# A change to a kernel

A Trainium2 kernel in Tile for eight cores. Each change is traced through the code before it is run; then its result is given, and at the end why.

## The reference

~~~python
import numpy as np
import jax
import jax.numpy as jnp
def _softmax(x, axis=-1):
    return jax.nn.softmax(x, axis=axis)
def _gelu(x):
    return jax.nn.gelu(x, approximate=True)
def _silu(x):
    return jax.nn.silu(x)
def _sigmoid(x):
    return jax.nn.sigmoid(x)
def _layernorm(x, axis=-1, eps=1e-05):
    m = jnp.mean(x, axis=axis, keepdims=True)
    v = jnp.var(x, axis=axis, keepdims=True)
    return (x - m) / jnp.sqrt(v + eps)
def _scatter_add(tgt, idx, src, axis=0):
    return tgt.at[idx].add(src)
def _segment_sum(src, seg, n):
    return jax.ops.segment_sum(src, seg, n)
kernel_name = 'mk_adj_seq_d1_adj_r2_ac45ef'
def setup_float32(seed: int=0):
    np.random.seed(seed)
    _w = jnp.asarray
    def _rec_inputs():
        import jax
        import jax.numpy as jnp
        _gk = jax.random.key(0)
        x = -0.0005207 + 1.001 * jax.random.normal(jax.random.fold_in(_gk, 1), (8, 2048, 128), jnp.float32)
        _w = (1.0 + jnp.arange(2048, dtype=jnp.float32)) ** (-0.5)
        _w = _w / _w.mean()
        _pij = jnp.clip(0.000976562 * _w[:, None] * _w[None, :], 0.0, 1.0)
        _a = jax.random.uniform(jax.random.fold_in(_gk, 2), (8, 2048, 2048)) < _pij
        _a = jnp.logical_or(_a, jnp.eye(2048, dtype=bool))
        _af = _a.astype(jnp.float32)
        _af = _af * jax.random.uniform(jax.random.fold_in(_gk, 3), (8, 2048, 2048), jnp.float32, 0.05, 1)
        adj = _af
        return (x, adj)
    x, adj = _rec_inputs()
    def _L0_gnn_setup():
        import jax, jax.numpy as jnp
        import numpy as np
        ALPHA = 0.2
        key = jax.random.key(0)
        ks = jax.random.split(key, 6)
        B, N, F_IN, F_OUT = (4, 2048, 128, 128)
        return {'input': jax.random.normal(ks[0], (B, N, F_IN), dtype=jnp.float32), 'adj': jax.random.uniform(ks[1], (B, N, N), dtype=jnp.float32), 'W': jax.random.normal(ks[2], (F_IN, F_OUT), dtype=jnp.float32) * (np.sqrt(2.0) / np.sqrt(F_IN)), 'a1': jax.random.normal(ks[3], (F_OUT, 1), dtype=jnp.float32) * 0.1, 'a2': jax.random.normal(ks[4], (F_OUT, 1), dtype=jnp.float32) * 0.1, 'bias': jax.random.normal(ks[5], (N, F_OUT), dtype=jnp.float32) * 0.02}
    _L0_gnn_all = _L0_gnn_setup()
    _L0_gnn_in = {k: v for k, v in _L0_gnn_all.items() if k in ('W', 'a1', 'a2', 'bias')}
    del _L0_gnn_all
    return {'x': x, 'adj': adj, 'L0_gnn_W': _L0_gnn_in['W'], 'L0_gnn_a1': _L0_gnn_in['a1'], 'L0_gnn_a2': _L0_gnn_in['a2'], 'L0_gnn_bias': _L0_gnn_in['bias']}
def reference_float32(x, adj, L0_gnn_W, L0_gnn_a1, L0_gnn_a2, L0_gnn_bias):
    import jax
    import jax.numpy as jnp
    def _L0_gnn_ref(input, adj, W, a1, a2, bias):
        import jax, jax.numpy as jnp
        import numpy as np
        ALPHA = 0.2
        h = jnp.einsum('bnf,fo->bno', input, W)
        f1 = h @ a1
        f2 = h @ a2
        e = f1 + jnp.swapaxes(f2, 1, 2)
        e = jnp.where(e >= 0, e, ALPHA * e)
        attention = jax.nn.softmax(adj * e, axis=1)
        h_prime = jnp.einsum('bij,bjo->bio', attention, h) + bias[None, :, :]
        return h_prime + input
    x = _L0_gnn_ref(x, adj, L0_gnn_W, L0_gnn_a1, L0_gnn_a2, L0_gnn_bias)
    return x
_drawn_inputs = setup_float32
def setup_float32(seed=0):
    import zlib
    import numpy as np
    out = dict(_drawn_inputs(seed))
    spreads = {}
    factors = {'L0_gnn_a1': 3.197, 'L0_gnn_a2': 2.793, 'L0_gnn_bias': 2.837}
    for name, (base, spread) in spreads.items():
        noise = np.random.default_rng([zlib.crc32(name.encode()), seed]).standard_normal(out[name].shape)
        drawn = base * np.exp(spread * noise) if base else spread * noise
        out[name] = jnp.asarray(drawn.astype(out[name].dtype))
    for name, factor in factors.items():
        out[name] = (out[name] * factor).astype(out[name].dtype)
    return out
def setup_inputs():
    return {k: jnp.asarray(v).astype(jnp.bfloat16) for k, v in setup_float32(0).items()}
def reference(**inputs):
    out = reference_float32(**{k: v.astype(jnp.float32) for k, v in inputs.items()})
    return jax.tree.map(lambda v: v.astype(jnp.bfloat16), out)
~~~

## The kernel

This version passes the check below.

~~~python
from contextlib import ExitStack
from concourse import mybir, bass
from concourse.masks import make_identity
from concourse.replica_groups import get_cc_xor_peer_info
B, N, F = 8, 2048, 128
P = 128
NT = N // P
NC, CW = 4, 512
BF = mybir.dt.bfloat16
FH = mybir.dt.float16
F32 = mybir.dt.float32
ACT = mybir.ActivationFunctionType
ALU = mybir.AluOpType
AX = mybir.AxisListType
ET = mybir.EngineType
KIND = "RRRRTTTTTTTTTTTT"
ADD = "DMPDMMMPPPDMPDPP"
XHAT = "AAAAAAAADDADDDDD"
ORDER = ("u0 u1 u2 t1 p0 u4 u6 u8 p1 u5 p2 t3 u3 r0 r1 p3 u7 p4 r2 u14 r3 p5 u9 r4 p6 "
         "u11 p7 r5 p8 r6 u12 u10 p9 r7 p10 r8 u15 p11 p12 r9 u13 r10 p13 p14 r11 r12 r13 p15 r14 r15")
POOL = "m1 a2 m4 a2 m5 a8 m6 a8 a7 a7 a9 m11 a9 a12 a14 a12 a15 a14 a15"
GATE = [-1, -1, -1, 0, 1, 3, 3, 4, 5, 7, 8, 8, 8, 8]
BIAS_AFTER = 8
UBUFS = 7
Z_LO, Z_HI, F_MAX = 1e-25, 1e25, 200.0
def input_shard_spec():
    return {
        "x": (("core_a", "core_b", "hbm"), None, None),
        "adj": (("core_a", "core_b", "hbm"), None, None),
    }
def safe_y(nc, epool, wpool, spool, yps, ops, adj_sb, KIND, col, block, xT, xj, wsp, f2, ident, take_y):
    H = N // 2
    f1 = [epool.tile([P, H], F32, name=f"f1f{h}", tag="u") for h in range(2)]
    for c in range(4):
        ps = yps.tile([P, 512], F32, name="f1g", tag=f"y{c}")
        for h in range(2):
            nc.tensor.matmul(ps[:], lhsT=wsp[:, 0, h:h + 1].to_broadcast([P, P]), rhs=xT[:, 512 * c:512 * c + 512],
                             start=(h == 0), stop=(h == 1))
        nc.vector.tensor_copy(out=f1[c // 2][:, 512 * (c % 2):512 * (c % 2) + 512], in_=ps[:])
    y = [yps.tile([P, 512], F32, name=f"yf{c}", tag=f"y{c}") for c in range(4)]
    for jt in range(NT):
        j = col[jt]
        m = spool.tile([P, 4], F32, name="m")
        z = spool.tile([P, 4], F32, name="zf")
        s, Pt = [], wpool.tile([P, N], BF, name="Pf", tag="Pt", bufs=4)
        for h in range(2):
            e = epool.tile([P, H], F32, name="ef", tag="u")
            nc.vector.tensor_scalar(out=e[:], in0=f1[h][:], scalar1=f2[:, j:j + 1], scalar2=None, op0=ALU.add)
            nc.vector.scalar_tensor_tensor(out=e[:], in0=e[:], scalar=0.2, in1=e[:], op0=ALU.mult, op1=ALU.max)
            if KIND[jt] == "T":
                a = adj_sb[jt][:, H * h:H * h + H]
            else:
                ps = ops.tile([P, H], BF, name="aTf", tag="o3")
                for t in range(8):
                    nc.tensor.transpose(ps[:, t * P:(t + 1) * P], block(jt, 8 * h + t), ident[:])
                a = ps[:]
            nc.vector.tensor_tensor(out=e[:], in0=a, in1=e[:], op=ALU.mult)
            nc.vector.tensor_reduce(out=m[:, h:h + 1], in_=e[:], axis=AX.X, op=ALU.max)
            s.append(e)
        nc.vector.tensor_tensor(out=m[:, 2:3], in0=m[:, 0:1], in1=m[:, 1:2], op=ALU.max)
        nc.vector.tensor_scalar(out=m[:, 3:4], in0=m[:, 2:3], scalar1=-1.0, scalar2=None, op0=ALU.mult)
        for h in range(2):
            nc.scalar.activation(out=Pt[:, H * h:H * h + H], in_=s[h][:], func=ACT.Exp, bias=m[:, 3:4], accum_out=z[:, h:h + 1])
        nc.vector.tensor_tensor(out=z[:, 2:3], in0=z[:, 0:1], in1=z[:, 1:2], op=ALU.add)
        nc.vector.reciprocal(out=z[:, 3:4], in_=z[:, 2:3])
        xh = spool.tile([P, F], BF, name="xf", tag="xh")
        nc.vector.tensor_scalar(out=xh[:], in0=xj[:, j, :], scalar1=z[:, 3:4], scalar2=None, op0=ALU.mult)
        for c in range(4):
            nc.tensor.matmul(y[c][:], lhsT=xh[:], rhs=Pt[:, 512 * c:512 * c + 512], start=(jt == 0), stop=(jt == NT - 1))
    for c in range(4):
        take_y(c, y)
def kernel(tc, ins, outs):
    nc = tc.nc
    x, adj = ins["x"], ins["adj"]
    W, a1, a2, bias = ins["L0_gnn_W"], ins["L0_gnn_a1"], ins["L0_gnn_a2"], ins["L0_gnn_bias"]
    out = outs[0]
    with ExitStack() as stack:
        cpool = stack.enter_context(tc.sbuf_pool(name="const", bufs=1))
        epool = stack.enter_context(tc.sbuf_pool(name="ework", bufs=UBUFS))
        wpool = stack.enter_context(tc.sbuf_pool(name="work", bufs=3))
        spool = stack.enter_context(tc.sbuf_pool(name="small", bufs=4))
        yps = stack.enter_context(tc.psum_pool(name="yps", bufs=1))
        psum = stack.enter_context(ExitStack())
        aps = psum.enter_context(tc.psum_pool(name="aps", bufs=2))
        xT = cpool.tile([P, N], BF, name="xT")
        xj = cpool.tile([P, NT, F], BF, name="xj")
        Wsb = cpool.tile([P, F], BF, name="Wsb")
        a12 = cpool.tile([P, 2], BF, name="a12")
        bi = cpool.tile([P, NT, F], BF, name="bi")
        adj_v = adj[0].rearrange("(t p) j -> p t j", p=P)
        loads, col = [], {}
        for k in range(NT):
            last = next((l for l in reversed(loads) if l[0] == "R"), None)
            if KIND[k] == "R" and last is not None and len(last[1]) == 1:
                last[1].append(k)
                continue
            loads.append((KIND[k], [k], sum(1 if l[0] == "T" else 2 for l in loads)))
        adj_sb = {}
        for i, (kind, tiles, c0) in enumerate(loads):
            tl = cpool.tile([P, N * len(tiles)], BF, name=f"adj{i}")
            for h, k in enumerate(tiles):
                adj_sb[k], col[k] = tl, c0 + h
        def load(i):
            kind, tiles, c0 = loads[i]
            src = adj[0][:, P * c0:P * (c0 + len(tiles))]
            dst = adj_sb[tiles[0]]
            if kind == "T":
                return nc.sync.dma_start_transpose(out=dst[:], in_=src)
            return nc.sync.dma_start(out=dst[:].rearrange("p (t w) -> p t w", t=NT), in_=src.rearrange("(t p) j -> p t j", p=P))
        nc.sync.dma_start(out=Wsb[:], in_=W[:, :])
        nc.sync.dma_start_transpose(out=xT[:], in_=x[0])
        nc.scalar.dma_start(out=a12[:, 0:1], in_=a1[:, :])
        nc.gpsimd.dma_start(out=a12[:, 1:2], in_=a2[:, :])
        ident = cpool.tile([P, P], BF, name="ident")
        make_identity(nc, ident[:])
        f08 = cpool.tile([P, N], FH, name="f08")
        f02 = cpool.tile([P, N], FH, name="f02")
        f12 = cpool.tile([P, NT, 2], F32, name="f12")
        f2 = f12[:, :, 1]
        f2n = cpool.tile([P, NT], F32, name="f2n")
        wz = cpool.tile([P, 512], BF, name="wz")
        Z = cpool.tile([P, NT], F32, name="Z")
        wact = cpool.tile([P, 1], F32, name="wact")
        WT = cpool.tile([P, F], BF, name="WT")
        wsp = cpool.tile([P, 2, 2], BF, name="wsp")
        yT = cpool.tile([P, N], BF, name="yT")
        ones = cpool.tile([P, 1], BF, name="ones")
        flg = cpool.tile([1, 1], mybir.dt.int32, name="flg")
        every = cpool.tile([P, B, NT * F], BF, name="every")
        sync_on = lambda d, m: tc.add_manual_dep(
            d.ins, m.ins.name, mybir.DependencyInfo(mybir.DependencyClass.Sync, mybir.DependencyReason.DATA), reason="pace the loads")
        with tc.manual_schedule(engines={ET.PE, ET.DVE, ET.Activation, ET.Pool, ET.SP}):
            for i in range(len(loads)):
                if GATE[i] < 0:
                    load(i)
            nc.vector.memset(wz[:], 0.0)
            nc.scalar.activation(out=wact[:], in_=wz[:, 0:1], func=ACT.Exp)
            warm = aps.tile([P, 512], F32, name="warm", tag="aT")
            def warm_mm(n, w=512):
                for _ in range(n):
                    nc.tensor.matmul(warm[:, 0:w], lhsT=wz[:, 0:P], rhs=wz[:, 0:w], start=True, stop=True)
            warm_mm(4)
            wt_ps = yps.tile([P, F], BF, name="wt_ps", tag="y0")
            nc.tensor.transpose(wt_ps[:], Wsb[:], ident[:])
            warm_mm(2)
            nc.vector.tensor_copy(out=WT[:], in_=wt_ps[:])
            wa_ps = yps.tile([P, 2], F32, name="wa_ps", tag="y1")
            nc.tensor.matmul(wa_ps[:], lhsT=WT[:], rhs=a12[:], start=True, stop=True)
            warm_mm(4)
            nc.vector.tensor_copy(out=wsp[:, :, 0], in_=wa_ps[:])
            nc.vector.tensor_tensor(out=wsp[:, :, 1], in0=wa_ps[:], in1=wsp[:, :, 0], op=ALU.subtract)
            f2_ps = aps.tile([P, NT, 2, 2], F32, name="f2_ps", tag="aT")
            f1_ps = [yps.tile([P, 512], F32, name=f"f1_{c}", tag=f"y{(c + 2) % 4}") for c in range(4)]
            for c in range(4):
                for h in range(2):
                    nc.tensor.matmul(f1_ps[c][:], lhsT=wsp[:, 0, h:h + 1].to_broadcast([P, P]), rhs=xT[:, 512 * c:512 * c + 512],
                                     start=(h == 0), stop=(h == 1))
                if c == 1:
                    for jt in range(NT):
                        nc.tensor.matmul(f2_ps[:, jt], lhsT=xT[:, P * jt:P * jt + P], rhs=wsp[:], start=True, stop=True)
            def evac(eng, dst, c, scale):
                if eng is nc.vector:
                    eng.tensor_scalar(out=dst[:, 512 * c:512 * c + 512], in0=f1_ps[c][:], scalar1=scale, scalar2=None, op0=ALU.mult)
                else:
                    eng.activation(out=dst[:, 512 * c:512 * c + 512], in_=f1_ps[c][:], func=ACT.Copy, scale=scale)
            evac(nc.vector, f08, 0, 0.8)
            evac(nc.scalar, f08, 1, 0.8)
            nc.vector.tensor_reduce(out=f12[:], in_=f2_ps[:], axis=AX.X, op=ALU.add)
            nc.vector.tensor_scalar(out=f2n[:], in0=f2, scalar1=-0.8, scalar2=None, op0=ALU.mult)
            evac(nc.vector, f08, 2, 0.8)
            evac(nc.scalar, f08, 3, 0.8)
            for c in range(4):
                evac(nc.scalar, f02, c, 0.2)
            bad = cpool.tile([P, 3 * NT], BF, name="bad")
            lim = cpool.tile([P, 3 * NT], F32, name="lim")
            def flag(lo, hi, sl, src):
                nc.vector.tensor_scalar(out=lim[:, sl], in0=src, scalar1=hi, scalar2=lo, op0=ALU.min, op1=ALU.max)
                nc.vector.tensor_tensor(out=bad[:, sl], in0=lim[:, sl], in1=src, op=ALU.not_equal)
            nc.gpsimd.memset(ones[:], 1.0)
            flag(-F_MAX, F_MAX, slice(NT, 3 * NT), f12[:].rearrange("p t a -> p (t a)"))
            xj_ps = [yps.tile([P, 8, F], BF, name=f"xj_ps{h}", tag=f"y{h + 2}") for h in range(2)]
            def st_x():
                for h in range(2):
                    for jt in range(8):
                        o = P * (8 * h + jt)
                        nc.tensor.transpose(xj_ps[h][:, jt, :], xT[:, o:o + P], ident[:])
                    nc.scalar.copy(out=xj[:, 8 * h:8 * h + 8, :], in_=xj_ps[h][:])
            us, ss, aTs, Pts, xhs, halves = {}, {}, {}, {}, {}, {}
            def st_u(jt):
                c = col[jt]
                u = us[jt] = epool.tile([P, N], FH, name="u", tag="u")
                nc.vector.tensor_scalar(out=u[:], in0=f08[:], scalar1=f2n[:, c:c + 1], scalar2=f2[:, c:c + 1],
                                        op0=ALU.max, op1=ALU.add)
                if ADD[jt] == "D":
                    nc.vector.tensor_tensor(out=u[:], in0=u[:], in1=f02[:], op=ALU.add)
            def st_a(jt):
                h = halves[jt] = halves.get(jt, -1) + 1
                sl = slice(1024 * h, 1024 * h + 1024)
                nc.gpsimd.tensor_tensor(out=us[jt][:, sl], in0=us[jt][:, sl], in1=f02[:, sl], op=ALU.add)
            def st_dma(jt):
                nc.gpsimd.dma_start(out=us[jt][:], in_=f02[:], accum_op=ALU.add)
            def block(jt, t):
                _, tiles, c0 = next(l for l in loads if jt in l[1])
                o = P * (len(tiles) * t + col[jt] - c0)
                return adj_sb[jt][:, o:o + P]
            def st_t(jt):
                if KIND[jt] == "T":
                    aTs[jt] = adj_sb[jt][:]
                elif jt not in aTs:
                    aT = aps.tile([P, N], BF, name="aT", tag="aT")
                    for t in range(NT):
                        nc.tensor.transpose(aT[:, t * P:(t + 1) * P], block(jt, t), ident[:])
                    aTs[jt] = aT[:]
            def st_m(jt):
                s = ss[jt] = wpool.tile([P, N], FH, name="s")
                m = nc.vector.tensor_tensor(out=s[:], in0=aTs[jt], in1=us[jt][:], op=ALU.mult)
                for i, after in enumerate(GATE):
                    if after == jt:
                        sync_on(load(i), m)
                if jt == BIAS_AFTER:
                    d = nc.sync.dma_start(out=bi[:].rearrange("p (c k) f -> p c (k f)", c=4),
                                          in_=bias[:, :].rearrange("(c p k) f -> p c (k f)", c=4, k=4))
                    sync_on(d, m)
            def st_e(jt):
                Pt = Pts[jt] = wpool.tile([P, N], BF, name="Pt", tag="Pt", bufs=4)
                nc.scalar.activation(out=Pt[:], in_=ss[jt][:], func=ACT.Exp, accum_out=Z[:, jt:jt + 1])
            def st_r(jt):
                rz = spool.tile([P, 1], F32, name="rz")
                nc.vector.reciprocal(out=rz[:], in_=Z[:, jt:jt + 1])
                xh = xhs[jt] = spool.tile([P, F], BF, name="xh", tag="xh")
                if XHAT[jt] == "D":
                    nc.vector.tensor_scalar(out=xh[:], in0=xj[:, col[jt], :], scalar1=rz[:], scalar2=None, op0=ALU.mult)
                else:
                    nc.scalar.activation(out=xh[:], in_=xj[:, col[jt], :], func=ACT.Copy, scale=rz[:])
            y = []
            def st_y(jt):
                for c in range(4):
                    nc.tensor.matmul(y[c][:], lhsT=xhs[jt][:], rhs=Pts[jt][:, 512 * c:512 * c + 512],
                                     start=(jt == 0), stop=(jt == NT - 1))
            pool_order = POOL.split()
            cc = None
            for tok in ORDER.split():
                op, k = tok[0], int(tok[1:])
                if op == "r" and k == NT - 1:
                    break
                if op == "u":
                    st_u(k)
                elif op == "t":
                    st_t(k)
                elif op == "p":
                    st_t(k)
                    st_m(k)
                    st_e(k)
                    if k == 0:
                        st_x()
                        y += [yps.tile([P, 512], F32, name=f"y{c}", tag=f"y{c}") for c in range(4)]
                else:
                    st_r(k)
                    st_y(k)
                while pool_order and int(pool_order[0][1:]) in us:
                    pt = pool_order.pop(0)
                    (st_a if pt[0] == "a" else st_dma)(int(pt[1:]))
                if cc is None and not pool_order and tok == "p15":
                    cc = stack.enter_context(tc.collective(replica_groups=[list(range(8))], shared_outs=[every[:]], sems=13))
            psum.close()
            with tc.psum_pool(name="ops", bufs=1) as ops:
                o_ps = {}
                def start_rows(c):
                    o = o_ps[c] = ops.tile([P, 512], F32, name=f"o{c}", tag=f"o{c}")
                    nc.tensor.matmul(o[:], lhsT=ident[:], rhs=bi[:, 4 * c:4 * c + 4, :], start=True, stop=False, skip_group_check=True)
                    for k in range(4):
                        nc.tensor.matmul(o[:, k * P:(k + 1) * P], lhsT=xT[:, 512 * c + k:512 * c + 512:4], rhs=ident[:],
                                         start=False, stop=False, skip_group_check=True)
                def rows(c):
                    for k in range(4):
                        nc.tensor.matmul(o_ps[c][:, k * P:(k + 1) * P], lhsT=yT[:, 512 * c + k:512 * c + 512:4], rhs=Wsb[:],
                                         start=False, stop=(k == 3), skip_group_check=True)
                def copy(c, dst, src):
                    if c % 2 == 0:
                        nc.scalar.copy(out=dst, in_=src)
                    else:
                        nc.vector.tensor_copy(out=dst, in_=src)
                def take_y(c, y):
                    copy(c, yT[:, 512 * c:512 * c + 512], y[c][:])
                for c in range(3):
                    start_rows(c)
                st_r(NT - 1)
                flag(Z_LO, Z_HI, slice(0, NT), Z[:])
                st_y(NT - 1)
                fl = ops.tile([1, 3 * NT], F32, name="fl", tag="o3")
                nc.tensor.matmul(fl[:], lhsT=ones[:], rhs=bad[:], start=True, stop=True)
                take_y(0, y)
                take_y(1, y)
                with nc.allow_low_precision(reason="a count of at most 6144 is exact"):
                    nc.vector.tensor_reduce(out=flg[:], in_=fl[:], axis=AX.X, op=ALU.add)
                take_y(2, y)
                take_y(3, y)
                unsafe = nc.values_load(flg[0:1, 0:1], engines=[ET.PE, ET.DVE, ET.Activation], min_val=0, max_val=P * 3 * NT)
                with tc.If(unsafe > 0):
                    safe_y(nc, epool, wpool, spool, yps, ops, adj_sb, KIND, col, block, xT, xj, wsp, f2, ident, take_y)
                start_rows(3)
                for c in range(4):
                    rows(c)
                    copy(c, every[:, 0, 512 * c:512 * c + 512], o_ps[c][:])
        out_v = out.rearrange("b (c p k) f -> p c b (k f)", c=4, k=4)
        pieces = [((1,), 0, 4)] + [(w, c, c + 1) for w in ((4, 5), (2, 3), (6, 7)) for c in range(4)]
        for arm in tc.SwitchCoreId([ET.Pool, ET.SP], n=128):
            rank = arm.logical % 8
            info = {r: get_cc_xor_peer_info(arm.logical - rank + r, r) for r in range(1, 8)}
            if rank:
                to = info[rank]
                for c in range(NC):
                    sl = slice(CW * c, CW * c + CW)
                    sem = next(cc.sems[i] for i, (who, lo, hi) in enumerate(pieces) if rank in who and lo <= c < hi)
                    cc.remote_dma(every[:, rank, sl], every[:, 0, sl], remote_sem=sem,
                                  pid=to.peer_pid, routing_id=to.peer_routing_id, dma_engine_mask=to.peer_dma_mask)
            else:
                cc.wait_entry_barrier(synchronizes=[])
                def write(who, lo, hi):
                    for b in who:
                        nc.sync.dma_start(out=out_v[:, lo:hi, b, :],
                                          in_=every[:, b, CW * lo:CW * hi].rearrange("p (c w) -> p c w", c=hi - lo))
                write((0,), 0, 2)
                write((0,), 2, 4)
                for i, (who, lo, hi) in enumerate(pieces):
                    n = (hi - lo) * sum(bin(info[r].peer_dma_mask).count("1") for r in who)
                    cc.wait_inc(cc.sems[i], n, acquire=[every[:, who[0]:who[-1] + 1, CW * lo:CW * hi]])
                    write(who, lo, hi)
~~~

## The check

Each version is built for the chip and then run in the instruction-level simulator with its race detector on. The run must end, and the outputs must be finite and agree with the reference within bounds. A version can fail by a data race, a semaphore race, a deadlock, NaN or inf, wrong values, a read of memory that it has not written, or a refusal by the build. The simulator fills memory that was never written with NaN and refuses most reads of bytes that still belong to an earlier tile. Tile gives a tile its slot at its first write; tiles of one tag take their slots in the order in which the code first writes them, while other ready work may be reordered; a deadlock over slots is found when the kernel is built. The race detector takes semaphore waits and drains, with what follows from them, as order. Queue order serves between TensorE's matmuls and transposes, except in the row-tile case below; on another engine it does not order a compute instruction's write after an earlier compute instruction's read, whatever the distance. It also counts as data races, when nothing orders them, two engines on one PSUM bank and 32-partition quadrant, reads included; two matmuls from different row tiles of one tiling mode into one bank and quadrant; and two Pool instructions in which different Q7 cores both read or both write the same 16 partitions, the cores being counted from each operand's start partition. A wait on an engine's compute instruction covers its earlier compute instructions. Most reads of SBUF or PSUM bytes last written under another tensor's name are refused, padding included.

## Change 1, to the kernel above

~~~diff
--- before.py
+++ after.py
@@ -16,13 +16,13 @@
 KIND = "RRRRTTTTTTTTTTTT"
 ADD = "DMPDMMMPPPDMPDPP"
 XHAT = "AAAAAAAADDADDDDD"
-ORDER = ("u0 u1 u2 t1 p0 u4 u6 u8 p1 u5 p2 t3 u3 r0 r1 p3 u7 p4 r2 u14 r3 p5 u9 r4 p6 "
-         "u11 p7 r5 p8 r6 u12 u10 p9 r7 p10 r8 u15 p11 p12 r9 u13 r10 p13 p14 r11 r12 r13 p15 r14 r15")
+ORDER = ("u0 f0 u1 u2 d0 t1 p0 u4 u6 u8 p1 u5 p2 t3 u3 d3 r0 r1 p3 u7 p4 r2 u14 r3 p5 u9 r4 p6 "
+         "u11 p7 r5 p8 r6 u12 u10 d10 p9 r7 p10 r8 u15 p11 p12 r9 u13 r10 p13 p14 r11 r12 r13 p15 r14 r15")
 POOL = "m1 a2 m4 a2 m5 a8 m6 a8 a7 a7 a9 m11 a9 a12 a14 a12 a15 a14 a15"
 GATE = [-1, -1, -1, 0, 1, 3, 3, 4, 5, 7, 8, 8, 8, 8]
 BIAS_AFTER = 8
 UBUFS = 7
-Z_LO, Z_HI, F_MAX = 1e-25, 1e25, 200.0
+Z_MAX, F_MAX = 1e25, 200.0
 def input_shard_spec():
     return {
         "x": (("core_a", "core_b", "hbm"), None, None),
@@ -107,8 +107,8 @@
             if kind == "T":
                 return nc.sync.dma_start_transpose(out=dst[:], in_=src)
             return nc.sync.dma_start(out=dst[:].rearrange("p (t w) -> p t w", t=NT), in_=src.rearrange("(t p) j -> p t j", p=P))
-        nc.sync.dma_start(out=Wsb[:], in_=W[:, :])
         nc.sync.dma_start_transpose(out=xT[:], in_=x[0])
+        nc.scalar.dma_start(out=Wsb[:], in_=W[:, :])
         nc.scalar.dma_start(out=a12[:, 0:1], in_=a1[:, :])
         nc.gpsimd.dma_start(out=a12[:, 1:2], in_=a2[:, :])
         ident = cpool.tile([P, P], BF, name="ident")
@@ -119,12 +119,13 @@
         f2 = f12[:, :, 1]
         f2n = cpool.tile([P, NT], F32, name="f2n")
         wz = cpool.tile([P, 512], BF, name="wz")
-        Z = cpool.tile([P, NT], F32, name="Z")
+        zr = cpool.tile([P, NT + 1, 2], F32, name="zr")
+        zs = cpool.tile([P, 1], F32, name="zs")
         wact = cpool.tile([P, 1], F32, name="wact")
         WT = cpool.tile([P, F], BF, name="WT")
         wsp = cpool.tile([P, 2, 2], BF, name="wsp")
         yT = cpool.tile([P, N], BF, name="yT")
-        ones = cpool.tile([P, 1], BF, name="ones")
+        ones = cpool.tile([P, 1], F32, name="ones")
         flg = cpool.tile([1, 1], mybir.dt.int32, name="flg")
         every = cpool.tile([P, B, NT * F], BF, name="every")
         sync_on = lambda d, m: tc.add_manual_dep(
@@ -171,13 +172,13 @@
             evac(nc.scalar, f08, 3, 0.8)
             for c in range(4):
                 evac(nc.scalar, f02, c, 0.2)
-            bad = cpool.tile([P, 3 * NT], BF, name="bad")
-            lim = cpool.tile([P, 3 * NT], F32, name="lim")
-            def flag(lo, hi, sl, src):
-                nc.vector.tensor_scalar(out=lim[:, sl], in0=src, scalar1=hi, scalar2=lo, op0=ALU.min, op1=ALU.max)
-                nc.vector.tensor_tensor(out=bad[:, sl], in0=lim[:, sl], in1=src, op=ALU.not_equal)
             nc.gpsimd.memset(ones[:], 1.0)
-            flag(-F_MAX, F_MAX, slice(NT, 3 * NT), f12[:].rearrange("p t a -> p (t a)"))
+            nc.gpsimd.memset(zr[:, 0, :], 0.0)
+            far = cpool.tile([P, NT, 2], F32, name="far")
+            def st_flag():
+                nc.vector.tensor_tensor(out=far[:], in0=f12[:], in1=f12[:], op=ALU.mult)
+                nc.vector.tensor_scalar(out=far[:], in0=far[:], scalar1=F_MAX ** 2, scalar2=1e30, op0=ALU.is_gt, op1=ALU.mult)
+                nc.vector.tensor_reduce(out=zr[:, 0, 0:1], in_=far[:].rearrange("p t a -> p (t a)"), axis=AX.X, op=ALU.add)
             xj_ps = [yps.tile([P, 8, F], BF, name=f"xj_ps{h}", tag=f"y{h + 2}") for h in range(2)]
             def st_x():
                 for h in range(2):
@@ -191,12 +192,12 @@
                 u = us[jt] = epool.tile([P, N], FH, name="u", tag="u")
                 nc.vector.tensor_scalar(out=u[:], in0=f08[:], scalar1=f2n[:, c:c + 1], scalar2=f2[:, c:c + 1],
                                         op0=ALU.max, op1=ALU.add)
-                if ADD[jt] == "D":
-                    nc.vector.tensor_tensor(out=u[:], in0=u[:], in1=f02[:], op=ALU.add)
             def st_a(jt):
                 h = halves[jt] = halves.get(jt, -1) + 1
                 sl = slice(1024 * h, 1024 * h + 1024)
                 nc.gpsimd.tensor_tensor(out=us[jt][:, sl], in0=us[jt][:, sl], in1=f02[:, sl], op=ALU.add)
+            def st_d(jt):
+                nc.vector.tensor_tensor(out=us[jt][:], in0=us[jt][:], in1=f02[:], op=ALU.add)
             def st_dma(jt):
                 nc.gpsimd.dma_start(out=us[jt][:], in_=f02[:], accum_op=ALU.add)
             def block(jt, t):
@@ -223,15 +224,15 @@
                     sync_on(d, m)
             def st_e(jt):
                 Pt = Pts[jt] = wpool.tile([P, N], BF, name="Pt", tag="Pt", bufs=4)
-                nc.scalar.activation(out=Pt[:], in_=ss[jt][:], func=ACT.Exp, accum_out=Z[:, jt:jt + 1])
+                nc.scalar.activation(out=Pt[:], in_=ss[jt][:], func=ACT.Exp, accum_out=zr[:, 1 + jt, 0:1])
             def st_r(jt):
-                rz = spool.tile([P, 1], F32, name="rz")
-                nc.vector.reciprocal(out=rz[:], in_=Z[:, jt:jt + 1])
+                rz = zr[:, 1 + jt, 1:2]
+                nc.vector.reciprocal(out=rz, in_=zr[:, 1 + jt, 0:1])
                 xh = xhs[jt] = spool.tile([P, F], BF, name="xh", tag="xh")
                 if XHAT[jt] == "D":
-                    nc.vector.tensor_scalar(out=xh[:], in0=xj[:, col[jt], :], scalar1=rz[:], scalar2=None, op0=ALU.mult)
+                    nc.vector.tensor_scalar(out=xh[:], in0=xj[:, col[jt], :], scalar1=rz, scalar2=None, op0=ALU.mult)
                 else:
-                    nc.scalar.activation(out=xh[:], in_=xj[:, col[jt], :], func=ACT.Copy, scale=rz[:])
+                    nc.scalar.activation(out=xh[:], in_=xj[:, col[jt], :], func=ACT.Copy, scale=rz)
             y = []
             def st_y(jt):
                 for c in range(4):
@@ -245,6 +246,10 @@
                     break
                 if op == "u":
                     st_u(k)
+                elif op == "f":
+                    st_flag()
+                elif op == "d":
+                    st_d(k)
                 elif op == "t":
                     st_t(k)
                 elif op == "p":
@@ -284,22 +289,22 @@
                     copy(c, yT[:, 512 * c:512 * c + 512], y[c][:])
                 for c in range(3):
                     start_rows(c)
+                nc.vector.tensor_reduce(out=zs[:], in_=zr[:, 0:NT, :].rearrange("p t a -> p (t a)"), axis=AX.X, op=ALU.add)
+                fl = ops.tile([1, 1], F32, name="fl", tag="o3")
+                nc.tensor.matmul(fl[:], lhsT=ones[:], rhs=zs[:], start=True, stop=False)
                 st_r(NT - 1)
-                flag(Z_LO, Z_HI, slice(0, NT), Z[:])
+                for h in range(2):
+                    nc.tensor.matmul(fl[:], lhsT=ones[:], rhs=zr[:, NT, h:h + 1], start=False, stop=(h == 1))
+                nc.vector.tensor_scalar(out=flg[:], in0=fl[:], scalar1=Z_MAX, scalar2=None, op0=ALU.is_le)
                 st_y(NT - 1)
-                fl = ops.tile([1, 3 * NT], F32, name="fl", tag="o3")
-                nc.tensor.matmul(fl[:], lhsT=ones[:], rhs=bad[:], start=True, stop=True)
-                take_y(0, y)
-                take_y(1, y)
-                with nc.allow_low_precision(reason="a count of at most 6144 is exact"):
-                    nc.vector.tensor_reduce(out=flg[:], in_=fl[:], axis=AX.X, op=ALU.add)
-                take_y(2, y)
-                take_y(3, y)
-                unsafe = nc.values_load(flg[0:1, 0:1], engines=[ET.PE, ET.DVE, ET.Activation], min_val=0, max_val=P * 3 * NT)
-                with tc.If(unsafe > 0):
+                for c in range(4):
+                    take_y(c, y)
+                safe = nc.values_load(flg[0:1, 0:1], engines=[ET.PE, ET.DVE, ET.Activation], min_val=0, max_val=1)
+                with tc.If(safe < 1, preferred_fallthrough_block=False):
                     safe_y(nc, epool, wpool, spool, yps, ops, adj_sb, KIND, col, block, xT, xj, wsp, f2, ident, take_y)
-                start_rows(3)
                 for c in range(4):
+                    if c == 3:
+                        start_rows(3)
                     rows(c)
                     copy(c, every[:, 0, 512 * c:512 * c + 512], o_ps[c][:])
         out_v = out.rearrange("b (c p k) f -> p c b (k f)", c=4, k=4)
@@ -317,6 +322,10 @@
             else:
                 cc.wait_entry_barrier(synchronizes=[])
                 def write(who, lo, hi):
+                    if hi - lo == 1:
+                        nc.sync.dma_start(out=out_v[:, lo, who[0]:who[-1] + 1, :],
+                                          in_=every[:, who[0]:who[-1] + 1, CW * lo:CW * hi])
+                        return
                     for b in who:
                         nc.sync.dma_start(out=out_v[:, lo:hi, b, :],
                                           in_=every[:, b, CW * lo:CW * hi].rearrange("p (c w) -> p c w", c=hi - lo))
~~~

### Trace

1. Diff, hunk by hunk.
- ORDER gains the tokens f0, d0, d3 and d10; Z_LO/Z_HI become Z_MAX.
- The load of `Wsb` moves from the sync to the scalar queue, after the transposing load of `xT`.
- `Z` becomes `zr` [P, 17, 2] F32; `zs` [P,1] is new; `ones` becomes F32.
- `bad`, `lim` and `flag` go; a Pool memset of `zr[:, 0, :]`, `far` and `st_flag` come.
- `st_u` loses its conditional add of `f02`; `st_d` holds that add.
- `st_e` and `st_r` use `zr[:, 1+jt, 0]` and `[.., 1]`; the `rz` tile goes.
- The loop dispatches f and d.
- The tail: `zs`, an accumulating `fl` [1,1] in tag o3, `flg` by `is_le`, an inverted If, `start_rows(3)` moved into the loop.
- `write` gains a one-DMA form for pieces of one chunk.

2. The moved add. Before, `if ADD[jt] == "D":` made `st_u` add `f02` for every D tile. By index, ADD "DMPDMMMPPPDMPDPP" reads 0 D, 1 M, 2 P, 3 D, 4 M, 5 M, 6 M, 7 P, 8 P, 9 P, 10 D, 11 M, 12 P, 13 D, 14 P, 15 P. The D tiles are 0, 3, 10 and 13. Now the add runs only where ORDER carries a d token. Trips:
- Tile 0: u0, f0, u1, u2, d0, t1, p0. The add stands before p0.
- Tile 3: u3 d3, then r0 r1 p3. Good.
- Tile 10: u10 d10, then p9 r7 p10. Good.
- Tile 13: "u13 r10 p13". There is no d13 anywhere in the two strings.

Could another path add it? POOL holds m1 m4 m5 m6 m11, and a for 2, 8, 7, 9, 12, 14, 15, two each. That is 5 + 7 tiles; with 0, 3 and 10 it makes 15 of 16. Tile 13 is in none, and `ADD` is no longer read by any line. So `st_m(13)` multiplies the adjacency by a `us[13]` that lacks `f02`.

3. What tile 13 then holds. `st_u` gives max(0.8 f1, -0.8 f2) + f2. Adding 0.2 f1 gives max(f1 + f2, 0.2(f1 + f2)), the leaky value. Without the add every score in tile 13 is low by 0.2 f1_i. The term depends on i, and the softmax runs over i (axis=1), so normalising over that axis does not cancel it.

4. Is the error large enough? `col`: loads 0 and 1 are R pairs starting at columns 0 and 2, and T tiles follow singly, so col[13] = 13 and j runs 1664..1791. `eye` keeps every diagonal entry, with a weight in 0.05..1, plus about one more neighbour per such column. f1 has a deviation near 1.41·0.1·3.197·11.3 = 5.1, f2 near 4.5, and e near 6.8.

Most scores are zero and contribute about 2047 to Z, so an edge matters when adj·e nears 7.6. Take e = 10, adj = 0.8, f1 = 7: exp(8) = 2981 gives attention 0.59. The missing 1.4·0.8 = 1.12 gives exp(6.88) = 973 and 0.32. Row i moves by about 0.27·h_j, with h_j of deviation 1.4, hence by roughly 0.4 against an output of order 1.

Several of the 128 columns have a score in that region, and all eight batches have the same fault. The bounds are not printed, but element errors of tenths are far above bf16 rounding. The finding stands as wrong values, with some doubt over a check that weighs only the whole norm.

5. Could something fail earlier? `us[13]` is written whole by `st_u`, so no unwritten read arises, and dropping an add leaves no wait unmet: Tile derives the waits from the accesses that exist. Its u slot is released after p13, as before.

6. `zr` coverage. `zs` reads `zr[:, 0:NT, :]`, slots 0..15. Slot 0 is written by the Pool memset (both columns), and `st_flag` then rewrites column 0. Slots 1..15 are jt 0..14: column 0 by p, column 1 by r. ORDER stops at r15, and r14 stands before it, so all are written. Slot 16 comes from p15 and `st_r(15)` before the matmuls that read it. A read of NaN is excluded. The Pool memset and the DVE rewrite are on tracked tile accesses, so Tile places the wait.

7. The accumulation in `fl`. The first matmul has start=True; then two with start=False, the last with stop=True. Could another start clear the bits between? `start_rows(0..2)` write tags o0..o2, other banks, and `st_y(15)` accumulates in the y banks after. Only `fl` sits in o3 until `start_rows(3)`. `aps` held two tiles of 4 KiB, four banks; ops takes four and yps four: eight in all. Operands are both F32, M = 1, output F32 in PSUM, which the Trainium skill's PSUM page allows.

DVE order: `zs`, reciprocal 15, `xh` 15, then `flg`. PE order: the `zs` matmul, the two `zr` matmuls, then `st_y(15)`. `flg` waits on PE work that waits only on earlier DVE work; no cycle.

8. `flg` semantics. `is_le` writes 1 when the total is at most 1e25. Z is at least 2000-odd or of a normal size here, reciprocals are small, and f12 stays far below 200, so `far` is 0 and safe is 1. The fallback is skipped, so it does not repair tile 13 either. `preferred_fallthrough_block` is a builder argument whose definition is not printed.

9. `start_rows(3)` now allocates o3 after `rows(2)`. Its first write waits for the `flg` read of `fl`, long past. `rows(3)` follows it. Closed.

10. The new write: `out_v[:, lo, b0:b1+1, :]` is (p, b, 512), and `every[:, b0:b1+1, 512·lo:512·hi]` is (p, b, 512). Shapes agree; the acquire names exactly those bytes. Piece (1,) with 0..4 keeps the old form. Semaphore count 13 = 1 + 3·4 is unchanged. `Wsb` on the scalar queue is a plain load; its readers wait through Tile.

11. Weighing. The new tail, slots and DMA forms close. The one fault met on every schedule is the absent d13: tile 13's scores miss 0.2·f1_i, finite and ordered, and values in the rows fed by strong edges of columns 1664..1791 come out wrong. The forecast is a mismatch with the reference.

Verdict before the run: it gives wrong values (chance of passing: 6 in 100).

### Result

The version gave wrong values.

~~~text
AssertionError: relative error 2.726288e-02 > 2e-2
assert 0.027262876326799232 < 0.02
~~~

## Trying a fix

Step 2 found this fault: `ORDER` has `u13` but no `d13`. The message's relative error 2.726288e-02 (limit 2e-2) is the missing `0.2 * f1` in tile 13's scores. The add belongs right after `u13`, before `p13` multiplies; tiles 0, 3 and 10 already have theirs.

~~~diff
--- before.py
+++ after.py
@@ -18,5 +18,5 @@
 XHAT = "AAAAAAAADDADDDDD"
 ORDER = ("u0 f0 u1 u2 d0 t1 p0 u4 u6 u8 p1 u5 p2 t3 u3 d3 r0 r1 p3 u7 p4 r2 u14 r3 p5 u9 r4 p6 "
-         "u11 p7 r5 p8 r6 u12 u10 d10 p9 r7 p10 r8 u15 p11 p12 r9 u13 r10 p13 p14 r11 r12 r13 p15 r14 r15")
+         "u11 p7 r5 p8 r6 u12 u10 d10 p9 r7 p10 r8 u15 p11 p12 r9 u13 d13 r10 p13 p14 r11 r12 r13 p15 r14 r15")
 POOL = "m1 a2 m4 a2 m5 a8 m6 a8 a7 a7 a9 m11 a9 a12 a14 a12 a15 a14 a15"
 GATE = [-1, -1, -1, 0, 1, 3, 3, 4, 5, 7, 8, 8, 8, 8]
~~~

With `d13`, all sixteen tiles receive `f02` exactly once: four by the Vector engine, five by accumulating DMA and seven by two Pool halves each. The add stands where `st_u(13)` made it before, in place on a live tile, so no slot or space total changes. The failing run reached the comparison, which leaves little room for a hidden fault; a second source of error in the values is the remaining doubt. Chance of passing: 95 in 100.

The patched version passed the check.

The run confirms that restoring the one add brings the error within the bound; the patched version was not run on a chip. The patch cures the fault and keeps all of the change, the `Wsb` load on the scalar queue included. It adds no order beyond that of the restored add and gives up nothing. The run took the values as drawn, so it does not test the fallback `safe_y`. `ADD` is still read by no line; a check of it against `ORDER` and `POOL` would be another place to guard.

## Why change 1 failed

The deciding rule comes from the code: the leaky value with slope 0.2 needs the 0.2 f1 term in every tile, and that term varies along the axis of the softmax, so normalising does not cancel it. A chip would leave out the same term (not run). The earlier kernel was protected by the condition inside `st_u`, which covered every D tile.

The trace in hindsight. The forecast was right, and by the real cause. Step 2 decided it, by matching ADD against the tokens of ORDER and POOL. Step 3's "every score in tile 13 is low by 0.2 f1_i" is true only of the value before `st_m(13)` multiplies it by the adjacency. The score itself misses adj·0.2·f1_i: nothing where there is no edge, and it comes out high where f1_i is negative. Step 4 uses the right product. Step 7's "waits only on earlier DVE work" is too narrow, since that PE work also needs the `Exp` of tile 15 and the load of `bi`; neither waits for `flg`, so there is still no cycle. Another clause of step 7 is false: "Only `fl` sits in o3 until `start_rows(3)`". Inside the If, `safe_y` takes tiles with `name="aTf", tag="o3"` from the same pool. This is harmless, because the group in `fl` is complete and `flg` has read it before the If. Step 8's "Z is at least 2000-odd" is loose but holds in substance: a negative score lowers the sum by less than one, and by the printed probabilities even the densest column has only some tens of edges among 2048 rows. Step 4's sizes were estimates; the result settles its doubt about the norm, by a narrow margin. Step 8 left `preferred_fallthrough_block` open; the patched version has the same line, builds and passes.

To carry over. When work guarded by a per-tile table is moved into a hand-written schedule, list every tile that the table marks and find its token before the step that uses the result.
